# A change to a kernel

A Trainium2 kernel in raw Bass. Each change is traced through the code before it is run; then its result is given, and at the end why.

## The inputs

From the reference program:

~~~python
kernel_name = 'mk_perceiver_d2_seqx_r4_9baca3'
~~~

The reference program's inputs, by name, type and shape:

~~~text
x: float32 [1, 128, 256]
ctx_1024: float32 [1, 12544, 256]
mask_BxSxS2_bf1: bool [1, 128, 12544]
L0_xattn_Wq: float32 [256, 256]
L0_xattn_Wkv: float32 [256, 512]
L0_xattn_Wo: float32 [256, 256]
L0_attn_Wq: float32 [256, 768]
L0_attn_Wk: float32 [256, 768]
L0_attn_Wv: float32 [256, 1536]
L0_attn_Wg: float32 [256, 1536]
L0_attn_Wo: float32 [1536, 256]
L0_attn_conv_q: float32 [768, 4]
L0_attn_conv_k: float32 [768, 4]
L0_attn_conv_v: float32 [1536, 4]
L0_attn_Wgk: float32 [256, 12]
L0_attn_Wb: float32 [256, 12]
L0_attn_b_b: float32 [12]
L0_attn_A_log: float32 [12]
L0_attn_dt_bias: float32 [12]
L0_attn_g_norm_weight: float32 [128]
L0_ffn_router_w: float32 [8, 256]
L0_ffn_router_b: float32 [8]
L0_ffn_expert_w: float32 [8, 256, 256]
L0_ffn_expert_b: float32 [8, 256]
L1_xattn_Wq: float32 [256, 256]
L1_xattn_bq: float32 [256]
L1_xattn_Wk: float32 [256, 256]
L1_xattn_bk: float32 [256]
L1_xattn_Wv: float32 [256, 256]
L1_xattn_bv: float32 [256]
L1_attn_Wqkv: float32 [768, 256]
L1_attn_Wout: float32 [256, 256]
L1_attn_Wgate: float32 [256, 256]
L1_attn_bgate: float32 [256]
L1_attn_decay_param: float32 [16]
L1_ffn_Wg: float32 [256, 8]
L1_ffn_bg: float32 [8]
L1_ffn_We: float32 [8, 256, 256]
L1_ffn_be: float32 [8, 256]
~~~

## The kernel

This version passes the check below. Parts that the changes do not touch are left out, as marked.

~~~python
from contextlib import ExitStack
import concourse.bass as bass
from concourse import mybir
F32 = mybir.dt.float32
BF16 = mybir.dt.bfloat16
U8 = mybir.dt.uint8
ALU = mybir.AluOpType
ACT = mybir.ActivationFunctionType
AX = mybir.AxisListType
P = 128
D = 256
DC = D // P
M = 12544
CT = 7
CH = CT * P
HT = (4, 3)
HW = (HT[0] * P, HT[1] * P)
HO = (0, HW[0])
HCH = CH // 2
NCH = M // CH
# ... lines 21 to 23 left out
TWO_ONES = 1.0 + 127.0 / 65536.0
H0, D0 = 4, 64
S0 = D0 ** -0.5
H1, D1 = 16, 16
S1 = D1 ** -0.5
# ... lines 29 to 31 left out
NJ = len(K_TERM)
KROWS = NJ * D1
KONES = KROWS + 3
VW = H1 * (D1 + 1) + D1 - 1
NH, DK, DV = 12, 64, 128
# ... lines 37 to 46 left out
def build(nc, a, out):
# ... lines 48 to 50 left out
    def S(name):
        if name not in sems:
            sems[name] = nc.alloc_semaphore(name)
        return sems[name]
    def renew(keep):
# ... lines 56 to 58 left out
        with nc.Block() as block:
            @block.gpsimd
            def _(pool):
                pool.nop()
    def some(value):
        return not (isinstance(value, int) and value <= 0)
    def nth(name):
        counts[name] = counts.get(name, 0) + 1
        return counts[name]
    def bc(ap, axis, shape):
        return ap.unsqueeze(axis).to_broadcast(shape)
    def wcols(w, c=DC):
        return w.rearrange("(c p) n -> p c n", c=c)
    def sb(st, name, shape, dt=F32):
        return st.enter_context(nc.sbuf_tensor(name, shape, dt))
# ... lines 74 to 79 left out
    with ctx:
        psum = ctx.enter_context(nc.psum_tensor("bank", [P, 8, 512], F32))
        bank = [psum[:, i, :] for i in range(8)]
# ... lines 83 to 87 left out
        onesb = sb(keep, "onesb", [P, P], BF16)
# ... lines 89 to 92 left out
        half = sb(keep, "half", [P, 2])
# ... lines 94 to 106 left out
        def ln_pool(pool, tag):
            pool.wait_ge(S(tag + "_var"), 1)
            pool.tensor_scalar(rstd[:], mv[:, 1:2], LN_EPS, None, ALU.add).then_inc(S(tag + "_rstd"), 1)
# ... lines 110 to 117 left out
        def ln_act(act, tag, b):
            act.wait_ge(S(tag + "_xnT"), 1)
            act.copy(hT[:].rearrange("p k t -> p (k t)"), bank[b][:, 0:D]).then_inc(S(tag + "_hT"), 1)
# ... lines 121 to 169 left out
        l0 = ExitStack()
        SQ = 32
        QC = D * SQ // P
        HG = HCH // SQ
# ... lines 174 to 178 left out
        ctx0 = sb(l0, "ctx0", [P, 2, CH // SQ, QC])
        ctxT0 = sb(l0, "ctxT0", [P, DC, CH])
        kT0 = sb(l0, "kT0", [P, DC, CH])
        v0 = sb(l0, "v0", [P, 2, CT, H0, D0])
        mask0 = sb(l0, "mask0", [P, 2, CH], U8)
        pen0 = sb(l0, "pen0", [P, CH], BF16)
        gate0 = sb(l0, "gate0", [P, 2])
        sc0 = sb(l0, "sc0", [P, 2, H0, CH])
        mx0 = sb(l0, "mx0", [P, H0, 2])
        top0 = sb(l0, "top0", [P, H0])
        neg0 = sb(l0, "neg0", [P, H0])
# ... lines 190 to 196 stand in the diff
        kt3 = [sb(l0, f"kt3{half}", [P, 3, DC, HW[half]], BF16) for half in range(2)]
        raw1 = v0[:, 1].rearrange("p t h d -> p (t h d)")[:, 0:3 * DC * D].rearrange("p (w c d) -> p w c d", w=3, c=DC)
        kscr = [nc.dram_tensor(f"kscr{half}", (NCH, NJ, P, DC, HW[half]), BF16).ap() for half in range(2)]
# ... lines 200 to 205 stand in the diff
                eng.dma_start(tile[j * SQ:(j + 1) * SQ], rows[:, :, j * QC:(j + 1) * QC]).then_inc(S(name), 16)
        def load_context(eng, c, s):
# ... lines 208 to 213 stand in the diff
            rows = input_rows(m)
            for j in range(P // SQ):
                sp.dma_start(tile[j * SQ:(j + 1) * SQ], rows[j]).then_inc(S(name), 16)
        with nc.Block() as block:
            @block.sync
            def _(sp):
# ... lines 220 to 224 left out
            def _(pool):
# ... lines 226 to 236 left out
                pool.memset(v[:, :, 0:H1 * (D1 + 1)].rearrange("p t (h d) -> p t h d", h=H1)[:, :, :, D1],
                            1.0).then_inc(S("v1_ones"), 1)
                pool.memset(v[:, :, H1 * (D1 + 1):], 0.0).then_inc(S("v1_ones"), 1)
            @block.vector
# ... lines 241 to 246 stand in the diff
            @block.tensor
            def _(pe):
                pe.wait_ge(S("ident"), 2)
# ... lines 250 to 255 left out
                                        start=(k == 0), stop=(k == DC - 1))
                ins.then_inc(S("q0_psum"), 1)
            @block.scalar
# ... lines 259 to 272 stand in the diff
            return NKV * c + KVO.index(op) + 1
        def steps(eng, step, last):
            step(0, 0, 0)
            with eng.Fori(0, (NCH - 2) // 2) as i:
                step(i * 2 + 1, 1, i)
                step(i * 2 + 2, 0, i + 1)
            last(NCH - 1, 1, (NCH - 2) // 2)
        with nc.Block() as block:
            @block.gpsimd
            def _(pool):
                pool.tensor_copy(identb[:], ident[:]).then_inc(S("identb"), 1)
                pool.wait_ge(S("identb"), nth("identb"))
                pool.memset(onesb[:], 1.0).then_inc(S("onesb"), 1)
                pool.wait_ge(S("onesb"), nth("onesb"))
# ... lines 287 to 334 left out
            def _(sp):
                def load(c, s):
                    if some(4 * (c - 1)):
                        sp.wait_ge(S("ctxT0"), 4 * (c - 1))
# ... lines 339 to 347 left out
                def store_values(c):
                    sp.wait_ge(S("kvread0"), kv_done("V6", c))
# ... lines 350 to 374 left out
                for half in range(2):
                    sp.wait_ge(S(f"kscr{half}"), 48 * NCH)
                    sp.wait_ge(S(f"vscr_{half}"), 16 * NCH // 2)
            @block.tensor
            def _(pe):
                def kv_free(op, c):
                    i = KVO.index(op)
                    if some(NKV * c + i - 1):
                        pe.wait_ge(S("kvread0"), NKV * c + i - 1)
                def side(op, c, s, n):
                    k = int(op[1:])
                    if op[0] == "K":
# ... lines 387 to 389 left out
                        pe.wait_ge(S("ctxT0"), 4 * c + 2 * half + 2)
# ... lines 391 to 394 left out
                        ins.then_inc(S("kv0"), 1)
# ... lines 396 to 402 left out
                    elif op[0] == "J":
# ... lines 404 to 410 left out
                        ins.then_inc(S("kv0"), 1)
# ... lines 412 to 422 left out
                    elif op[0] == "V":
# ... lines 424 to 430 left out
                        ins.then_inc(S("kv0"), 1)
                def turn_exps(c, s, t):
                    pe.wait_ge(S("exp0"), 8 * c + (4 if (t + 1) * P <= HCH else 8))
                    if some(CT * c + t - 1):
                        pe.wait_ge(S("pT0"), CT * c + t - 1)
                    for h in range(H0):
                        ins = pe.transpose(bank[PT[(s + t) % 2]][:, h * P:(h + 1) * P],
                                           sc0[:, s, h, t * P:(t + 1) * P], ident[:])
                    ins.then_inc(S("pt0"), 1)
                def values(c, s, t):
                    pe.wait_ge(S("pT0"), CT * c + t + 1)
                    if t == 0:
                        if some(c):
                            pe.wait_ge(S("ots0"), c)
# ... lines 445 to 451 stand in the diff
                    pe.wait_ge(S("ots0"), c + 1)
                    pe.wait_ge(S("acc0"), 4 * c + 1)
                    for j in range(H0 // 2):
                        ins = pe.transpose(bank[OB][:, j * P:(j + 1) * P], ots0[:, j * P:(j + 1) * P], ident[:])
                    ins.then_inc(S("ob0"), 1)
# ... lines 457 to 472 stand in the diff
            @block.vector
            def _(dve):
# ... lines 475 to 488 stand in the diff
                        if k == 0:
                            dve.wait_ge(S("pen0"), c + 1)
                            if some(CT * (c - 1)):
                                dve.wait_ge(S("pt0"), CT * (c - 1))
                        dve.memset(gate0[:, k % 2:k % 2 + 1], 0.0)
                        dve.tensor_tensor_reduce(out=sc0[:, s, h, half * HCH:(half + 1) * HCH],
                                                 in0=bank[SX[k % 2]][:, 0:HCH],
                                                 in1=pen0[:, half * HCH:(half + 1) * HCH], scale=1.0,
                                                 scalar=LOWEST, op0=ALU.add, op1=ALU.max,
                                                 accum_out=mx0[:, h, half:half + 1]).then_inc(S("smread0"), 1)
                    elif op[0] == "W":
                        dve.wait_ge(S("raw1_in"), 144)
                        quarters = raw1.rearrange("p w c (i d) -> p w (c i) d", d=QC)
                        for i in range(DC):
                            for b in range(DC):
                                dve.transpose(WTk[:, i, b * P:(b + 1) * P].rearrange("p (d h) -> p h d", d=D1),
                                              quarters[:, 1, b * (P // SQ):(b + 1) * (P // SQ), i * SQ:(i + 1) * SQ]
                                              ).then_inc(S("WT1"), 1)
                            dve.transpose(Wv01[:, i, 1, :], quarters[:, 2, :, i * SQ:(i + 1) * SQ]).then_inc(S("WT1"), 1)
                    elif op[0] == "M":
                        running_maximum(dve, "0", c, s, mx0, top0, run0, 8, 2)
                        if some(8 * c):
                            dve.wait_ge(S("exp0"), 8 * c)
                        dve.tensor_scalar(neg0[:], run0[:, s], -1.0, None, ALU.mult).then_inc(S("neg0"), 1)
                        if some(c - 1):
                            dve.wait_ge(S("f0"), c - 1)
                        dve.tensor_tensor(dm0[:, s], run0[:, 1 - s], run0[:, s], ALU.subtract).then_inc(S("dm0"), 1)
                def read_out(c):
                    dve.wait_ge(S("pv0"), CT * (c + 1))
                    dve.wait_ge(S("acc0"), 4 * c + 1)
                    dve.tensor_copy(ots0[:], bank[OT][:, 0:H0 // 2 * P]).then_inc(S("ots0"), 1)
                def rescale(c, s):
                    dve.wait_ge(S("acc0"), 4 * c + 1)
                    dve.wait_ge(S("f0"), c + 1)
                    dve.tensor_tensor(acc0[:], acc0[:], bc(f0[:, s, :], 2, [P, H0, D0 + 1]), ALU.mult).then_inc(S("acc0"), 1)
                    for half in range(2):
                        dve.wait_ge(S("acc0"), 4 * c + 2 + half)
                        dve.tensor_tensor(acc0[:, :, D0], acc0[:, :, D0], den0[:, s, :, half],
                                          ALU.add).then_inc(S("acc0"), 1)
                    dve.wait_ge(S("ob0"), c + 1)
                    dve.tensor_tensor(acc0[:, :, 0:D0], acc0[:, :, 0:D0],
                                      bank[OB][:, 0:D].rearrange("p (h d) -> p h d", h=H0),
                                      ALU.add).then_inc(S("acc0"), 1)
                def penalty(c, s, n):
                    dve.wait_ge(S(f"mask0_{s}"), 16 * n + 16)
                    if some(8 * c):
                        dve.wait_ge(S("smread0"), 8 * c)
                    dve.tensor_scalar(pen0[:], mask0[:, s], MASKED, -MASKED, ALU.mult,
# ... lines 537 to 543 stand in the diff
                    for op in ALL0:
                        side(op, c + 1, 1 - s, n + s)
                        if op == "T1":
                            penalty(c + 1, 1 - s, n + s)
                        if op == "T2" and not (isinstance(c, int) and c == 0):
# ... lines 549 to 556 left out
            def _(act):
                def side(op, c, s, n):
                    k = int(op[1:])
                    if op[0] == "K":
                        half, b = k // 2, k % 2
                        act.wait_ge(S("kv0"), kv_done(op, c))
                        if some(8 * c):
                            act.wait_ge(S("sm0"), 8 * c)
                        act.copy(kT0[:, b, half * HCH:(half + 1) * HCH],
                                 bank[kv_bank(op, s)][:, 0:HCH]).then_inc(S("kvread0"), 1)
                    elif op[0] == "W":
                        act.wait_ge(S("WT1_psum"), 1)
                        act.copy(WTq[:].rearrange("p k o -> p (k o)"), bank[PT[0]]).then_inc(S("WT1"), 1)
                    elif op[0] == "J":
                        half, b = k // 2, k % 2
                        act.wait_ge(S("kv0"), kv_done(op, c))
                        if isinstance(c, int) and c == 0 and k == 0:
                            act.wait_ge(S("b1_in"), 48)
                        if some(4 * c + k - 1):
                            act.wait_ge(S("k31"), 4 * c + k - 1)
                        act.activation(kf[:, k % 2, 0:HW[half]], bank[kv_bank(op, s)][:, 0:HW[half]], ACT.Identity,
                                       bias=b1[:, 1, b:b + 1]).then_inc(S("kvread0"), 1)
                    elif op[0] == "V":
                        act.wait_ge(S("kv0"), kv_done(op, c))
                        if some(CT * (c - 1)):
                            act.wait_ge(S("pv0"), CT * (c - 1))
                        if k == 0:
                            if isinstance(c, int) and c == 0:
                                act.wait_ge(S("v1_ones"), 2)
                            if some(16 * n):
                                act.wait_ge(S(f"vscr_{s}"), 16 * n)
                        act.copy(v0[:, s, k], bank[kv_bank(op, s)][:, 0:D].rearrange("p (h d) -> p h d", h=H0))
                        act.copy(v1s[:, s, k, 0:H1 * (D1 + 1)].rearrange("p (h d) -> p h d", h=H1)[:, :, 0:D1],
                                 bank[kv_bank(op, s)][:, D:2 * D].rearrange("p (h d) -> p h d", h=H1)
                                 ).then_inc(S("kvread0"), 1)
                    elif op[0] == "E":
                        exps(c, s, 0, k)
                    elif op[0] == "F":
                        act.wait_ge(S("dm0"), c + 1)
                        act.activation(f0[:, s, :], dm0[:, s, :], ACT.Exp).then_inc(S("f0"), 1)
                def exps(c, s, half, h):
                    cols = slice(half * HCH, (half + 1) * HCH)
                    act.wait_ge(S("neg0"), c + 1)
                    act.activation(sc0[:, s, h, cols], sc0[:, s, h, cols], ACT.Exp, bias=neg0[:, h:h + 1],
# ... lines 601 to 621 stand in the diff
        gd = ExitStack()
        xpad = sb(gd, "xpad", [P, 2 * KB, P + TAPS - 1])
        cv = sb(gd, "cv", [P, CB, P])
# ... lines 625 to 636 left out
        R = sb(gd, "R", [P, NH, P])
# ... lines 638 to 642 left out
        X = sb(gd, "X", [P, NH, P])
# ... lines 644 to 665 left out
        with nc.Block() as block:
            @block.gpsimd
            def _(pool):
# ... lines 669 to 672 left out
                def add_taps(g):
# ... lines 674 to 676 left out
                    pool.tensor_tensor(c, t[3], t[2], ALU.add).then_inc(S("tapsum"), 1)
                    pool.wait_ge(S("tapsum"), nth("tapsum"))
                    pool.tensor_tensor(c, c, t[1], ALU.add).then_inc(S("tapsum"), 1)
                    pool.wait_ge(S("tapsum"), nth("tapsum"))
                    pool.tensor_tensor(c, c, t[0], ALU.add).then_inc(S("convp"), 1)
# ... lines 682 to 688 left out
                pool.tensor_tensor(DT[:], Ec[:], bc(tri[:], 1, [P, NH, P]), ALU.mult).then_inc(S("DT"), 1)
# ... lines 690 to 694 left out
                pool.tensor_tensor(sg[:], sg[:], bc(gnw[:], 1, [P, NH, DV]), ALU.mult).then_inc(S("sgw"), 1)
# ... lines 696 to 699 left out
            def _(dve):
# ... lines 701 to 704 left out
                dve.reciprocal(rd0[:], rd0[:]).then_inc(S("o0step"), 1)
# ... lines 706 to 709 left out
                dve.tensor_tensor(o3, acc0[:, :, 0:D0], bc(rd0[:], 2, [P, H0, D0]), ALU.mult).then_inc(S("o0"), 1)
                dve.wait_ge(S("o0"), nth("o0"))
                dve.wait_ge(S("x1_psum"), 1)
                dve.tensor_tensor(xres[:], xres[:], bank[6][:, 0:D], ALU.add).then_inc(S("x1"), 1)
# ... lines 714 to 716 left out
                dve.tensor_tensor(gz[:], bank[7][:, 0:2 * NH], gbias[:], ALU.add).then_inc(S("gstep"), 1)
# ... lines 718 to 737 left out
                dve.tensor_tensor(R[:], bc(tri[:], 1, [P, NH, P]), bc(gk[:], 2, [P, NH, P]), ALU.mult).then_inc(S("R"), 1)
# ... lines 739 to 784 left out
                            dve.tensor_tensor(X[:, hb(g)], X[:, hb(g)], b4(XB[g]), ALU.subtract).then_inc(S("X"), 1)
# ... lines 786 to 821 left out
            def _(act):
# ... lines 823 to 928 left out
            def _(pe):
# ... lines 930 to 1084 left out
        def experts(tag, router, router_rows, router_bias, expert_bias, top, last, loads=None, clears=None, turned=None):
# ... lines 1086 to 1110 left out
            with nc.Block() as block:
                @block.sync
                def _(sp):
# ... lines 1114 to 1126 left out
                def _(pool):
# ... lines 1128 to 1133 left out
                def _(pe):
# ... lines 1135 to 1172 left out
                def _(act):
# ... lines 1174 to 1180 left out
                    if router_rows:
                        act.wait_ge(S(n("rwT_psum")), 1)
                        act.copy(rwT[:].rearrange("p k e -> p (k e)"), bank[1][:, 0:DC * E]).then_inc(S(n("rwT")), 1)
# ... lines 1184 to 1191 left out
                    act.copy(wtT[:], bank[1][0:E, 0:P]).then_inc(S(n("wtT")), 1)
                @block.vector
                def _(dve):
# ... lines 1195 to 1197 left out
                    dve.tensor_tensor(lg[:], bank[2][:, 0:E], rb[:], ALU.add).then_inc(S(n("step")), 1)
                    dve.wait_ge(S(n("step")), nth(n("step")))
                    dve.tensor_reduce(best[:], lg[:], AX.X, ALU.max).then_inc(S(n("step")), 1)
# ... lines 1201 to 1204 left out
                    for r in range(top):
                        if r:
                            dve.scalar_tensor_tensor(out=lg[:], in0=pick[:], scalar=LOWEST, in1=lg[:], op0=ALU.mult,
                                                         op1=ALU.add).then_inc(S(n("step")), 1)
                            dve.wait_ge(S(n("step")), nth(n("step")))
                            dve.tensor_reduce(best[:], lg[:], AX.X, ALU.max).then_inc(S(n("step")), 1)
# ... lines 1211 to 1215 left out
                        dve.tensor_reduce(best[:], eq[:], AX.X, ALU.max).then_inc(S(n("step")), 1)
# ... lines 1217 to 1219 left out
                        if r:
                            dve.tensor_tensor(chosen[:], chosen[:], pick[:], ALU.add).then_inc(S(n("step")), 1)
# ... lines 1222 to 1228 left out
                    dve.tensor_reduce(total[:], ex[:] if top == 1 else wt[:], AX.X, ALU.add).then_inc(S(n("step")), 1)
                    dve.wait_ge(S(n("step")), nth(n("step")))
                    dve.reciprocal(total[:], total[:]).then_inc(S(n("step")), 1)
# ... lines 1232 to 1234 left out
                    for e in range(E):
                        dve.wait_ge(S(n("y")), e // 2 + 1)
                        dve.scalar_tensor_tensor(out=xres[:], in0=bank[(5, 6, 7, 0)[e // 2]][:, (e % 2) * D:(e % 2 + 1) * D],
                                                     scalar=wt[:, e:e + 1], in1=xres[:], op0=ALU.mult, op1=ALU.add).then_inc(S(n("step")), 1)
                        dve.wait_ge(S(n("step")), nth(n("step")))
                    dve.wait_ge(S(n("bias_psum")), 1)
                    dve.tensor_tensor(xres[:], xres[:], bank[2][:, 0:D], ALU.add).then_inc(S(n("x")), 1)
# ... lines 1242 to 1246 left out
        dec = sb(lw, "dec", [P, DC])
# ... lines 1248 to 1255 left out
        R1, PR = 3, 8
        qrows = sb(l1, "qrows", [KONES, 2, H1, P], BF16)
        krows = [sb(l1, f"krows{half}", [KONES, R1, H1, HW[half]], BF16) for half in range(2)]
# ... lines 1259 to 1263 left out
        HP = 32
        neg1 = sb(l1, "neg1", [P, H1])
        n31 = sb(l1, "n31", [P, 3, HP], BF16)
        n3T1 = sb(l1, "n3T1", [3 * HP, 2, P], BF16)
# ... lines 1268 to 1270 left out
        q3 = sb(l1, "q3", [P, 3, DC, P], BF16)
        qf = sb(l1, "qf", [P, DC, P])
        def gather(sp, c, half):
            sp.dma_start(krows[half][0:KROWS, c % R1].rearrange("r h m -> r (h m)"),
                         kscr[half][c].rearrange("j (d h) b m -> (j d) (h b m)", d=D1)
                         ).then_inc(S(f"krows{half}_{c % R1}"), 16)
        def fetch_values(sp, c):
            sp.dma_start(v1[:, c % R1].rearrange("p t w -> p (t w)"),
                         vscr[c].rearrange("p t w -> p (t w)")).then_inc(S(f"v1_{c % R1}"), 16)
        def l1_loads(sp):
# ... lines 1281 to 1284 left out
            for c in range(DC):
                sp.dma_start(dec[:, c:c + 1], dp[c].unsqueeze(1).to_broadcast([HL // DC, DL]).unsqueeze(2)
                             ).then_inc(S("dec_in"), 16)
# ... lines 1288 to 1296 stand in the diff
        def l1_clears(pool):
            pool.memset(n31[:], 0.0).then_inc(S("n31_zero"), 1)
            pool.memset(acc1[:], 0.0).then_inc(S("acc1"), 1)
            pool.memset(run1[:], LOWEST).then_inc(S("run1_lowest"), 1)
        renew(("ew0_in",))
        experts("moe0", a["L0_ffn_router_w"], True, a["L0_ffn_router_b"], a["L0_ffn_expert_b"], 1, False,
                l1_loads, l1_clears)
        SM1, ST1, OT1 = (0, 2), (4, 5, 6), 7
# ... lines 1305 to 1319 stand in the diff
                    if c > 0:
                        yield "R", c - 1, 0
                elif op == "M":
                    if c + 1 < NCH:
                        yield "M", c + 1, 0
# ... lines 1325 to 1330 left out
        SMSEQ = PRO1 + tuple(op for c in range(NCH) for t in range(CT) for k in range(SLOTS) for op in plan1(c, t, k)) + (("R", NCH - 1, 0),)
        SMPOS = {op: i for i, op in enumerate(SMSEQ)}
        def sm_bank(op):
            return SM1[SMPOS[op] % 2]
        def krow(h):
            return h % (P // D1) * DC + h // (P // D1)
# ... lines 1337 to 1347 stand in the diff
                sp.wait_ge(S("q3"), 3)
                sp.dma_start(qscr.rearrange("k (b p) q -> p (k b) q", b=DC),
                             q3[:].rearrange("p k b q -> p (k b) q")).then_inc(S("qscr"), 16)
                sp.wait_ge(S("qscr"), 16)
                for j in range(NJ):
                    sp.dma_start(qrows[j * D1:(j + 1) * D1, 0],
                                 qscr[Q_TERM[j]].rearrange("(h d) q -> d h q", d=D1)).then_inc(S("qrows_in"), 16)
                sp.wait_ge(S("qrows_in"), 16 * NJ)
                sp.dma_start(qrows[0:KROWS, 1], qrows[0:KROWS, 0]).then_inc(S("qrows_copy"), 16)
                gather(sp, 1, 0)
# ... lines 1358 to 1364 stand in the diff
                    if R1 <= c + 2 < NCH:
                        sp.wait_ge(S("st1"), UNITS * c)
# ... lines 1367 to 1374 stand in the diff
                    else:
                        late_weights(sp, c + 3 - NCH)
            @block.gpsimd
            def _(pool):
                def maximum(c):
# ... lines 1380 to 1384 left out
                    pool.tensor_scalar(n31[:, 0, 0:H1], run1[:, s], -1.0, None, ALU.mult).then_inc(S("maxstep1"), 1)
# ... lines 1386 to 1389 left out
                    pool.tensor_tensor(neg1[:], neg1[:], n31[:, 0, 0:H1], ALU.subtract).then_inc(S("maxstep1"), 1)
                    pool.wait_ge(S("maxstep1"), 4 * c + 3)
                    pool.tensor_copy(n31[:, 1, 0:H1], neg1[:]).then_inc(S("maxstep1"), 1)
                    pool.wait_ge(S("maxstep1"), 4 * c + 4)
                    pool.tensor_tensor(n31[:, 2, 0:H1], neg1[:], n31[:, 1, 0:H1], ALU.subtract).then_inc(S("n31"), 1)
                def rescale(c):
                    pool.wait_ge(S("acc1"), 2 * c + 1)
# ... lines 1397 to 1402 stand in the diff
                pool.affine_select(out=v, in_=v, compare_op=ALU.is_ge, fill=0.0, base=0,
                                              pattern=[[-DL, P // DL], [0, DL]], channel_multiplier=1).then_inc(S("blk16"), 1)
                pool.wait_ge(S("blk16"), nth("blk16"))
                pool.affine_select(out=v, in_=v, compare_op=ALU.is_ge, fill=0.0, base=DL - 1,
                                              pattern=[[DL, P // DL], [0, DL]], channel_multiplier=-1).then_inc(S("blk16"), 1)
                for c in range(NCH):
# ... lines 1409 to 1413 left out
            def _(pe):
                def sm_free(op):
                    i = SMPOS[op] - 2
                    if i >= 0:
                        kind, c, h = SMSEQ[i]
                        if kind == "S":
                            pe.wait_ge(S("smread1"), H1 * c + h + 1)
                        elif kind == "M":
                            pe.wait_ge(S("n3T1"), c + 1)
                        else:
                            pe.wait_ge(S("acc1"), 2 * c + 3)
                def score(c, h):
                    r, b = c % R1, sm_bank(("S", c, h))
                    if h == 0:
                        for half in range(2):
                            pe.wait_ge(S(f"krows{half}_{r}"), 16 * (c // R1 + 1))
# ... lines 1430 to 1439 left out
                def turn(c):
                    pe.wait_ge(S("ots1"), c + 1)
                    sm_free(("R", c, 0))
                    b = sm_bank(("R", c, 0))
                    for j in range(4):
                        ins = pe.transpose(bank[b][:, j * P:(j + 1) * P], ots1[:, j * P:(j + 1) * P], ident[:])
                    ins.then_inc(S("ob1"), 1)
                def side(kind, c, h):
                    if kind == "S":
                        score(c, h)
                    elif kind == "M":
                        turn_maximum(c)
                    else:
                        turn(c)
                def scores(c, u):
# ... lines 1455 to 1464 stand in the diff
                    cols = slice((t - half * HT[0]) * P, (t - half * HT[0] + 1) * P)
                    for i in range(GH):
                        h = GH * j + i
                        ins = pe.matmul(bank[ST1[g % 3]][:, i * P:(i + 1) * P], krows[half][:, c % R1, krow(h), cols],
                                        qrows[:, c % 2, h, :], start=True, stop=True)
                    ins.then_inc(S("st1"), 1)
                def values(c, u):
                    t, j, g = u // 4, u % 4, UNITS * c + u
                    pe.wait_ge(S("exp1"), g + 1)
                    if u == 0:
                        if some(c):
                            pe.wait_ge(S("ots1"), c)
                        pe.wait_ge(S(f"v1_{c % R1}"), 16 * (c // R1 + 1))
                    for i in range(GH):
                        h = GH * j + i
                        ins = pe.matmul(bank[OT1][32 * i:32 * i + 32, j * P:(j + 1) * P],
                                        v1[:, c % R1, t, h * (D1 + 1):h * (D1 + 1) + 32],
                                        p1[:, g % PR, i * P:(i + 1) * P],
                                        start=(u == 0), stop=(t == CT - 1), skip_group_check=True)
                    ins.then_inc(S("pv1"), 1)
# ... lines 1485 to 1520 left out
            def _(dve):
                def query():
                    dve.wait_ge(S("q1_psum"), 1)
                    for b in range(DC):
                        dve.tensor_scalar(qf[:, b], bank[5][:, b * P:(b + 1) * P], b1[:, 0, b:b + 1], S1,
                                                    ALU.add, ALU.mult).then_inc(S("qf"), 1)
                        dve.wait_ge(S("qf"), nth("qf"))
                    dve.tensor_copy(q3[:, 0], qf[:]).then_inc(S("q3"), 1)
                    dve.wait_ge(S("q3"), nth("q3"))
                    dve.tensor_tensor(qf[:], qf[:], q3[:, 0], ALU.subtract).then_inc(S("qf"), 1)
                    dve.wait_ge(S("qf"), nth("qf"))
                    dve.tensor_copy(q3[:, 1], qf[:]).then_inc(S("q3"), 1)
                    dve.wait_ge(S("q3"), nth("q3"))
                    dve.tensor_tensor(q3[:, 2], qf[:], q3[:, 1], ALU.subtract).then_inc(S("q3"), 1)
                    dve.wait_ge(S("q3"), nth("q3"))
                def largest(c, h):
                    b = sm_bank(("S", c, h))
                    dve.wait_ge(S("sm1"), H1 * c + h + 1)
                    dve.tensor_reduce(mx1[:, c % 2, h:h + 1],
                                      psum[:, b:b + 2, :].rearrange("p b n -> p (b n)")[:, 0:CH],
                                      AX.X, ALU.max).then_inc(S("smread1"), 1)
                def read_out(c):
                    dve.wait_ge(S("pv1"), UNITS * (c + 1))
# ... lines 1544 to 1546 left out
                def running(c):
                    s = c % 2
                    dve.wait_ge(S("smread1"), H1 * (c + 1))
# ... lines 1550 to 1552 left out
                def add_values(c):
                    dve.wait_ge(S("acc1"), 2 * c + 2)
                    dve.wait_ge(S("ob1"), c + 1)
                    dve.tensor_tensor(acc1[:], acc1[:],
                                      bank[sm_bank(("R", c, 0))].rearrange("p (h d) -> p h d", h=H1)[:, :, 0:D1 + 1],
                                      ALU.add).then_inc(S("acc1"), 1)
                def side(kind, c, h):
                    if kind == "S":
                        largest(c, h)
                        if h == H1 - 1:
                            running(c)
# ... lines 1564 to 1578 stand in the diff
                for c in range(NCH):
                    if some(c):
                        read_out(c - 1)
                    for t in range(CT):
                        for k in range(SLOTS):
                            for op in plan1(c, t, k):
                                side(*op)
                read_out(NCH - 1)
                add_values(NCH - 1)
            @block.scalar
            def _(act):
# ... lines 1590 to 1595 stand in the diff
                    g = UNITS * c + u
                    act.wait_ge(S("st1"), g + 1)
                    if some(g - PR + 1):
                        act.wait_ge(S("pv1"), g - PR + 1)
# ... lines 1600 to 1606 left out
                act.activation(dec[:], dec[:], ACT.Exp, scale=-1.0).then_inc(S("edec"), 1)
# ... lines 1608 to 1635 left out
        with nc.Block() as block:
            @block.gpsimd
            def _(pool):
                ln_pool(pool, "ln3")
            @block.vector
            def _(dve):
                dve.reciprocal(rd1[:], acc1[:, :, D1]).then_inc(S("lstep"), 1)
                dve.wait_ge(S("lstep"), nth("lstep"))
                o3 = o1[:].rearrange("p (h d) -> p h d", h=H1)
                dve.tensor_tensor(o3, acc1[:, :, 0:D1], bc(rd1[:], 2, [P, H1, D1]), ALU.mult).then_inc(S("lstep"), 1)
                dve.wait_ge(S("lstep"), nth("lstep"))
# ... lines 1647 to 1652 stand in the diff
                dve.wait_ge(S("eng"), 1)
                dve.scalar_tensor_tensor(out=q4, in0=b4(3), scalar=0.0, in1=ng[:], op0=ALU.max,
                                         op1=ALU.add).then_inc(S("phi"), 1)
                dve.wait_ge(S("phi"), 1)
                for c in range(DC):
                    d = dec[:, c:c + 1].to_broadcast([P, P])
                    dve.tensor_tensor_scan(scan[:, 2 + c], d, qkv[:, 2 + c], 0.0, ALU.mult, ALU.add).then_inc(S("lstep"), 1)
# ... lines 1660 to 1664 left out
                for c in range(DC):
                    d = dec[:, c:c + 1].to_broadcast([P, P])
                    dve.tensor_tensor_scan(scan[:, c], d, kvp[:, c], 0.0, ALU.mult, ALU.add).then_inc(S("lstep"), 1)
# ... lines 1668 to 1672 left out
                dve.reciprocal(rden[:], rden[:]).then_inc(S("rden"), 1)
# ... lines 1674 to 1681 left out
                dve.tensor_tensor(kvp[:], kvp[:], qkv[:, 4:6], ALU.add).then_inc(S("mixed"), 1)
                dve.wait_ge(S("x5_psum"), 1)
                dve.tensor_tensor(xres[:], xres[:], bank[5][:, 0:D], ALU.add).then_inc(S("x5"), 1)
                dve.wait_ge(S("x5"), nth("x5"))
            @block.scalar
            def _(act):
                def expert(i):
                    act.wait_ge(S("moe1eT_psum"), i + 1)
                    act.copy(eT1[:, :, i, :], bank[EB[i % 4]][:].rearrange("p (k o) -> p k o", k=DC)).then_inc(S("moe1eT"), 1)
# ... lines 1691 to 1694 left out
                act.copy(qkv[:, 4:6], bank[4][:, 0:D].rearrange("p (c t) -> p c t", c=2)).then_inc(S("vl"), 1)
# ... lines 1696 to 1706 left out
            def _(pe):
# ... lines 1708 to 1767 left out
~~~

## The check

Each version is built for the chip and then run in the instruction-level simulator with its race detector on. The run must end, and the outputs must be finite and agree with the reference within bounds. A version can fail by a data race, a semaphore race, a deadlock, NaN or inf, wrong values, a read of memory that it has not written, or a refusal by the build. The simulator fills memory that was never written with NaN and refuses most reads of bytes that still belong to an earlier tile.

## Change 1, to the kernel above

~~~diff
--- before.py
+++ after.py
@@ -190,7 +190,8 @@
         dm0 = sb(l0, "dm0", [P, 2, H0])
         f0 = sb(l0, "f0", [P, 2, H0])
         den0 = sb(l0, "den0", [P, 2, H0, 2])
-        pT0 = sb(l0, "pT0", [P, 2, H0 * P])
+        NPT = 4
+        pT0 = sb(l0, "pT0", [P, NPT, H0 * P])
         ots0 = sb(l0, "ots0", [P, H0 // 2 * P])
         v1s = sb(l0, "v1s", [P, 2, CT, VW])
         kf = sb(l0, "kf", [P, 2, HW[0]])
@@ -200,6 +201,15 @@
         vscr = nc.dram_tensor("vscr", (NCH, P, CT, VW), F32).ap()
         ctx_rows = a["ctx_1024"].rearrange("b m d -> (b m) d")
         mask_rows = a["mask_BxSxS2_bf1"].rearrange("b q m -> (b q) m")
+        SX, KV, PT, OT, OB = (0, 3), (1, 2), (4, 5), 6, 7
+        PLAN0 = (
+            "X0", "R", "X1", "T0", "T1", "X2", "T2", "T3", "K0", "K1", "P0", "P1", "X3", "K2", "K3", "S0", "S1", "X4", "J0",
+            "S2", "S3", "X5", "P2", "P3", "V0", "S4", "S5", "J1", "S6", "S7", "M0", "X6", "V1", "E0", "E1", "E2", "E3", "P4", "P5",
+            "V2", "V3", "J2", "V4", "V5", "P6", "V6", "F0", "J3")
+        ALL0 = tuple(op for op in PLAN0 if op[0] not in "XRP")
+        PRO0 = ALL0[0:8] + ("W0",) + ALL0[8:]
+        KVO = tuple(op for op in ALL0 if op[0] in "KJV")
+        NKV = len(KVO)
         def load_quarters(eng, tile, m, name):
             rows = m.rearrange("(i t) d -> t i d", t=SQ)
             for j in range(P // SQ):
@@ -208,6 +218,15 @@
             for half in range(2):
                 load_quarters(eng, ctx0[:, s, half * HG:(half + 1) * HG], ctx_rows[bass.ds(c * CH + half * HCH, HCH), :],
                               f"ctx0_{s}_{half}")
+        def turn_context(dve, k, c, s, n):
+            half, i = k // 2, k % 2
+            if i == 0:
+                dve.wait_ge(S(f"ctx0_{s}_{half}"), 64 * n + 64)
+            if k == 0 and some(NKV * c):
+                dve.wait_ge(S("kv0"), NKV * c)
+            groups = slice(half * HG, (half + 1) * HG)
+            dve.transpose(ctxT0[:, i, half * HCH:(half + 1) * HCH],
+                          ctx0[:, s, groups, i * SQ:(i + 1) * SQ]).then_inc(S("ctxT0"), 1)
         def input_rows(m):
             return m.rearrange("(j k c) o -> j c k o", k=DC, c=SQ)
         def load_permuted(sp, tile, m, name):
@@ -241,6 +260,8 @@
             def _(dve):
                 dve.wait_ge(S("x_in"), 16)
                 ln_dve(dve, "ln0")
+                for k in range(4):
+                    turn_context(dve, k, 0, 0, 0)
                 dve.wait_ge(S("q0_psum"), 1)
                 dve.tensor_scalar(q0[:].rearrange("p b q -> p (b q)"), bank[1][:, 0:D], S0, None,
                                   ALU.mult).then_inc(S("q0"), 1)
@@ -259,14 +280,6 @@
             def _(act):
                 load_context(act, 0, 0)
                 ln_act(act, "ln0", 0)
-        SX, KV, PT, OT, OB = (0, 3), (1, 2), (4, 5), 6, 7
-        PLAN0 = ((("T0", "T1"), ("T2", "T3")), (("K0", "K1"), ("K2", "K3")), (("S0", "S1"), ("J0", "S2", "S3")),
-                 (("V0", "S4", "S5"), ("J1", "S6", "S7", "M0")), (("V1", "E0", "E1", "E2", "E3"), ("V2", "V3")),
-                 (("J2",), ("V4", "V5")), (("V6", "F0"), ("J3",)))
-        ALL0 = tuple(op for before, after in PLAN0 for op in before + after)
-        PRO0 = ALL0[0:8] + ("W0",) + ALL0[8:]
-        KVO = tuple(op for op in ALL0 if op[0] in "KJV")
-        NKV = len(KVO)
         def kv_bank(op, s):
             return KV[(s + KVO.index(op)) % 2]
         def kv_done(op, c):
@@ -445,7 +458,7 @@
                     pe.wait_ge(S("kvread0"), kv_done(f"V{t}", c))
                     for h in range(H0):
                         ins = pe.matmul(bank[OT][h % 2 * D0:(h % 2 + 1) * D0, h // 2 * P:(h // 2 + 1) * P],
-                                        v0[:, s, t, h, :], pT0[:, (s + t) % 2, h * P:(h + 1) * P],
+                                        v0[:, s, t, h, :], pT0[:, t % NPT, h * P:(h + 1) * P],
                                         start=(t == 0 and h < 2), stop=(t == CT - 1), skip_group_check=True)
                     ins.then_inc(S("pv0"), 1)
                 def turn(c):
@@ -457,16 +470,16 @@
                 for op in PRO0:
                     side(op, 0, 0, 0)
                 def step(c, s, n, ahead=True):
-                    turn_exps(c, s, 0)
-                    if not (isinstance(c, int) and c == 0):
-                        turn(c - 1)
-                    for t in range(CT):
-                        if t + 1 < CT:
-                            turn_exps(c, s, t + 1)
-                        for op in PLAN0[t][0] if ahead else ():
-                            side(op, c + 1, 1 - s, n + s)
-                        values(c, s, t)
-                        for op in PLAN0[t][1] if ahead else ():
+                    for op in PLAN0:
+                        k = int(op[1:] or 0)
+                        if op[0] == "X":
+                            turn_exps(c, s, k)
+                        elif op[0] == "R":
+                            if not (isinstance(c, int) and c == 0):
+                                turn(c - 1)
+                        elif op[0] == "P":
+                            values(c, s, k)
+                        elif ahead:
                             side(op, c + 1, 1 - s, n + s)
                 steps(pe, step, lambda c, s, n: step(c, s, n, False))
                 turn(NCH - 1)
@@ -475,14 +488,7 @@
                 def side(op, c, s, n):
                     k = int(op[1:])
                     if op[0] == "T":
-                        half, i = k // 2, k % 2
-                        if i == 0:
-                            dve.wait_ge(S(f"ctx0_{s}_{half}"), 64 * n + 64)
-                        if k == 0 and some(NKV * c):
-                            dve.wait_ge(S("kv0"), NKV * c)
-                        groups = slice(half * HG, (half + 1) * HG)
-                        dve.transpose(ctxT0[:, i, half * HCH:(half + 1) * HCH],
-                                      ctx0[:, s, groups, i * SQ:(i + 1) * SQ]).then_inc(S("ctxT0"), 1)
+                        turn_context(dve, k, c, s, n)
                     elif op[0] == "S":
                         half, h = k // H0, k % H0
                         dve.wait_ge(S("sm0"), 8 * c + k + 1)
@@ -537,7 +543,8 @@
                                       ALU.add).then_inc(S("pen0"), 1)
                 penalty(0, 0, 0)
                 for op in PRO0:
-                    side(op, 0, 0, 0)
+                    if op[0] != "T":
+                        side(op, 0, 0, 0)
                 def step(c, s, n):
                     if not (isinstance(c, int) and c == 0):
                         read_out(c - 1)
@@ -601,21 +608,21 @@
                                    accum_out=den0[:, s, h, half:half + 1]).then_inc(S("exp0"), 1)
                 def take_exps(c, s, t):
                     act.wait_ge(S("pt0"), CT * c + t + 1)
-                    if some(CT * c + t - 1):
-                        act.wait_ge(S("pv0"), CT * c + t - 1)
-                    u = (s + t) % 2
-                    act.copy(pT0[:, u, :], bank[PT[u]][:]).then_inc(S("pT0"), 1)
+                    freed = CT * c + t - NPT + 1 if t >= NPT else CT * (c - 1) + min(t + NPT, CT - 1) + 1
+                    if some(freed):
+                        act.wait_ge(S("pv0"), freed)
+                    act.copy(pT0[:, t % NPT, :], bank[PT[(s + t) % 2]][:]).then_inc(S("pT0"), 1)
                 for op in PRO0:
                     side(op, 0, 0, 0)
                 def step(c, s, n, ahead=True):
-                    take_exps(c, s, 0)
-                    for t in range(CT):
-                        if t + 1 < CT:
-                            take_exps(c, s, t + 1)
-                        if t == 0:
-                            for h in range(H0):
-                                exps(c, s, 1, h)
-                        for op in PLAN0[t][0] + PLAN0[t][1] if ahead else ():
+                    for op in PLAN0:
+                        k = int(op[1:] or 0)
+                        if op[0] == "X":
+                            take_exps(c, s, k)
+                            if k == 1:
+                                for h in range(H0):
+                                    exps(c, s, 1, h)
+                        elif op[0] not in "RP" and ahead:
                             side(op, c + 1, 1 - s, n + s)
                 steps(act, step, lambda c, s, n: step(c, s, n, False))
         l0.close()
@@ -1288,9 +1295,6 @@
             sp.dma_start(bg[:], a["L1_attn_bgate"].rearrange("(c p) -> p c", c=DC),
                          allow_slow_non_contiguous=True).then_inc(S("bg_in"), 16)
             sp.dma_start(bv1[:], a["L1_xattn_bv"].partition_broadcast(P)).then_inc(S("bv1_in"), 16)
-            for half in range(2):
-                ones = krows[half][KROWS:KONES].rearrange("p s h m -> p (s h m)").rearrange("p (n m) -> p n m", m=P)
-                sp.dma_start(ones, bc(onesb[0:3, :], 1, [3, R1 * H1 * HW[half] // P, P])).then_inc(S("krows_ones"), 16)
             gather(sp, 0, 0)
             gather(sp, 0, 1)
             fetch_values(sp, 0)
@@ -1305,15 +1309,15 @@
         LB = (6, 7, 0, 1, 2)
         UNITS = CT * H1 // GH
         SLOTS = 3
-        SPLIT = 8
+        SPLIT = 7
         PLAN1 = (
-            (("S8",), ("S9",), ("R",)),
-            (("S10",), ("S11",), ("S12",)),
-            (("S13",), ("S14",), ("S15",)),
-            (("S0",), ("S1",), ()),
-            (("M",), ("S2",), ("S3",)),
-            (("S4",), ("S5",), ()),
-            (("S6",), ("S7",), ()))
+            (("S7",), ("S8",), ("R",)),
+            (("S9",), ("S10",), ("S11",)),
+            (("S12",), ("S13",), ("S14",)),
+            (("S15",), ("S0",), ()),
+            (("S1",), ("M",), ("S2",)),
+            (("S3",), ("S4",), ()),
+            (("S5",), ("S6",), ()))
         def plan1(c, t, k):
             for op in PLAN1[t][k]:
                 if op == "R":
@@ -1337,11 +1341,6 @@
         with nc.Block() as block:
             @block.sync
             def _(sp):
-                def rows(c):
-                    sp.wait_ge(S("n3T1"), c + 1)
-                    for k in range(3):
-                        sp.dma_start(qrows[KROWS + k:KROWS + k + 1, c % 2],
-                                     n3T1[k * HP:k * HP + H1, c % 2, :]).then_inc(S(f"mrow1_{c % 2}"), 16)
                 def late_weights(sp, part):
                     if part == 0:
                         sp.dma_start(ew[:], a["L1_ffn_We"].rearrange("e (c p) d -> p (e c) d", p=P)).then_inc(S("moe1ew_in"), 16)
@@ -1358,7 +1357,6 @@
                 gather(sp, 1, 1)
                 fetch_values(sp, 1)
                 gather(sp, 2, 0)
-                rows(0)
                 gather(sp, 2, 1)
                 fetch_values(sp, 2)
                 for c in range(NCH):
@@ -1367,8 +1365,6 @@
                         gather(sp, c + 2, 1)
                         sp.wait_ge(S("pv1"), UNITS * c)
                         fetch_values(sp, c + 2)
-                    if c + 1 < NCH:
-                        rows(c + 1)
                     if c + 3 < NCH:
                         sp.wait_ge(S("st1"), UNITS * c + HT[0] * 4)
                         gather(sp, c + 3, 0)
@@ -1397,6 +1393,11 @@
                     pool.wait_ge(S("f1"), c + 1)
                     pool.tensor_tensor(acc1[:], acc1[:], bc(f1[:, c % 2, :], 2, [P, H1, D1 + 1]), ALU.mult).then_inc(S("acc1"), 1)
                 ln_pool(pool, "ln2")
+                pool.wait_ge(S("q3"), 3)
+                for half in range(2):
+                    pool.memset(krows[half][KROWS:KONES].rearrange("p s h m -> p (s h m)").bitcast(F32),
+                                TWO_ONES).then_inc(S("krows_ones"), 1)
+                    pool.wait_ge(S("krows_ones"), half + 1)
                 pool.memset(blk16[:], 1.0).then_inc(S("blk16"), 1)
                 pool.wait_ge(S("blk16"), nth("blk16"))
                 v = blk16[:].rearrange("p (b u) -> p b u", u=DL)
@@ -1455,10 +1456,10 @@
                     t, j, g = u // 4, u % 4, UNITS * c + u
                     if u == 0:
                         if c == 0:
-                            pe.wait_ge(S("krows_ones"), 32)
+                            pe.wait_ge(S("krows_ones"), 2)
                         if c == 1:
                             pe.wait_ge(S("qrows_copy"), 16)
-                        pe.wait_ge(S(f"mrow1_{c % 2}"), 48 * (c // 2 + 1))
+                        pe.wait_ge(S(f"mrow1_{c % 2}"), 16 * (c // 2 + 1))
                     if some(g - 2):
                         pe.wait_ge(S("exp1"), g - 2)
                     half = t // HT[0]
@@ -1564,15 +1565,9 @@
                     elif kind == "R":
                         add_values(c)
                 ln_dve(dve, "ln2")
-                query()
                 dve.wait_ge(S("bv1_in"), 16)
                 dve.tensor_tensor(xres[:], xres[:], bv1[:], ALU.add).then_inc(S("x3"), 1)
-                dve.wait_ge(S("edec"), 1)
-                dve.tensor_scalar(dec[:], dec[:], 1.0, None, ALU.add).then_inc(S("decstep"), 1)
-                dve.wait_ge(S("decstep"), nth("decstep"))
-                dve.reciprocal(dec[:], dec[:]).then_inc(S("decstep"), 1)
-                dve.wait_ge(S("decstep"), nth("decstep"))
-                dve.tensor_scalar(dec[:], dec[:], 1e-8, None, ALU.max).then_inc(S("dec"), 1)
+                query()
                 dve.wait_ge(S("bg_in"), 16)
                 for op in PRO1:
                     side(*op)
@@ -1590,6 +1585,11 @@
                 def rows_of_maximum(c):
                     act.wait_ge(S("mt1"), c + 1)
                     act.copy(n3T1[:, c % 2, :], bankb[sm_bank(("M", c, 0))][0:3 * HP, 0:P]).then_inc(S("n3T1"), 1)
+                    act.wait_ge(S("n3T1"), c + 1)
+                    if some(c - 1):
+                        act.wait_ge(S("st1"), UNITS * (c - 1))
+                    act.dma_start(qrows[KROWS:KONES, c % 2],
+                                  n3T1[:, c % 2, :].rearrange("(k h) q -> k h q", h=HP)[:, 0:H1]).then_inc(S(f"mrow1_{c % 2}"), 16)
                     act.wait_ge(S("dm1"), c + 1)
                     act.activation(f1[:, c % 2, :], dm1[:, c % 2, :], ACT.Exp).then_inc(S("f1"), 1)
                 def softmax(c, u):
@@ -1647,6 +1647,13 @@
                 dve.tensor_tensor(xres[:], xres[:], o1[:], ALU.add).then_inc(S("lstep"), 1)
                 dve.wait_ge(S("lstep"), nth("lstep"))
                 ln_dve(dve, "ln3")
+                dve.wait_ge(S("edec"), 1)
+                dve.tensor_scalar(dec[:], dec[:], 1.0, None, ALU.add).then_inc(S("decstep"), 1)
+                dve.wait_ge(S("decstep"), nth("decstep"))
+                dve.reciprocal(dec[:], dec[:]).then_inc(S("decstep"), 1)
+                dve.wait_ge(S("decstep"), nth("decstep"))
+                dve.tensor_scalar(dec[:], dec[:], 1e-8, None, ALU.max).then_inc(S("dec"), 1)
+                dve.wait_ge(S("dec"), 1)
                 q4 = qkv[:, 0:4]
                 dve.wait_ge(S("qkv_psum"), 1)
                 dve.tensor_scalar(ng[:], b4(3), 0.0, None, ALU.min).then_inc(S("ng"), 1)
~~~

### Trace

1. Hunks in order.
 - pT0 grows to `NPT = 4` slots.
 - SX/KV/PT and a flat PLAN0 move up.
 - `turn_context` is factored out, and chunk 0's four calls go to the ln0 block on the vector queue.
 - `values` reads `t % NPT`.
 - The PE and ACT steps walk PLAN0; `take_exps` waits on a new `freed`.
 - The DMA of ones into krows becomes two Pool memsets.
 - PLAN1 and SPLIT shift to 7.
 - `rows` (three SP DMAs per chunk) becomes one ACT DMA; the mrow1 count goes 48 → 16.
 - `query` moves after x3; the dec arithmetic moves after ln3.

2. Space: pT0 goes from 2·512·4 = 4096 to 8192 bytes per partition. The printed l0 tiles come to roughly 115 KiB, but the resident weights are left out, so the total cannot be formed. The l1 krows alone take 49152 + 36864 bytes, so l0 does not look like the peak phase.

3. Does `turn_context` read ctx0 too early in the ln0 block? `load_context(act, 0, 0)` stands first on ACT there. Each half gets four DMAs of 16, and the wait is `64 * n + 64` = 64 with n = 0. The kv0 wait is skipped at c = 0 because `some(0)` is false. ctxT0 ends at 4, as when the prologue made it, and the vector prologue now skips "T". NKV is defined above the function. No second transpose of chunk 0 remains.

4. Slot reuse of pT0. For t = 4, 5, 6 the earlier users are t = 0, 1, 2 of the same chunk, and `freed` = 7c+1, 7c+2, 7c+3. For t = 0, 1, 2 they are t = 4, 5, 6 of chunk c−1: 7(c−1)+5, +6, +7. For t = 3 the last user is t = 3, and min(7, 6) = 6 asks for 7c, more than needed. At c = 0 the values are −2, −1, 0, 0, all skipped. At c = 1, t = 0 it is 5. Exact or conservative throughout.

5. Can the new order lock PE and ACT? X4 on PE wants pT0 ≥ 7c+3 (ACT's X2 copy), and X5 wants 7c+4 (the X3 copy, slot 3, pv0 ≥ 7c, met by last step's P6). ACT's X4 wants pv0 7c+1, and P0 precedes X3 on PE. ACT's X5 wants 7c+2 from P1, also earlier. ACT's X6 wants 7c+3 from P2, which PE issues before X6. X3 on PE wants exp0 ≥ 8c+8; ACT issues `exps(c, s, 1, h)` right after X1, before K0. The K/J/V order in KVO is the same fifteen names as before. No circular wait appears.

6. Other buffers under the new order. R still follows X0, and P0 waits ots0 ≥ c, given by `read_out(c-1)` at the head of the vector step. V's copy waits pv0 ≥ 7(c'−1), with c' = c+1, met by the preceding step. S0 overwrites sc0 only after pt0 ≥ 7(c'−1). PT bank parity (s+t)%2 agrees with 7c+t modulo 2, so the `CT * c + t - 1` wait still frees the bank.

7. krows ones: bf16 1.0 is 0x3F80, and 0x3F803F80 is 1 + 16256/2^23 = 1 + 127/65536 = TWO_ONES. Row lengths 3·16·512 and 3·16·384 are even. Gathers write partitions 0:KROWS, the memset KROWS:KONES, so they are disjoint. PE waits for 2, one increment per half, ordered by the Pool wait. The Pool gate q3 ≥ 3 needs `query`, which needs only rstd from Pool, given before. K_TERM is on a left-out line, so the start partition cannot be checked.

8. PLAN1: S7..S15, then S0..S6, covers sixteen heads, matching SPLIT = 7; S15 is at t = 3 slot 0, before M at t = 4 slot 1, so `running` precedes the maximum. `sm_bank` and `sm_free` follow SMPOS and adapt. How PRO1 and `plan1` use SPLIT is left out.

9. The ACT row DMA. It waits n3T1 ≥ c+1 for its own copy. Slot c%2 was last read by chunk c−2, finished at st1 = 28(c−1), which is the added wait; c = 1 skips it with no earlier reader in that slot. mrow1 gives 16 per use, and PE waits 16·(c//2+1). Overwriting n3T1 for c follows mt1, which follows PE's mrow1 wait for c−2. Ordering closes.

10. Is its source pattern sound? `n3T1[:, c % 2, :].rearrange("(k h) q -> k h q", h=HP)[:, 0:H1]` has k stepping 32 partitions and h one partition, in a non-leading dim. The Trainium skill's DMA page says such an SBUF-side pattern builds and runs on the chip, but takes the partition from dim 0 only, so the bytes come from the same partition's row beyond the tensor. Read flat, partition·row + element, it names partitions 32k+h, exactly the three old DMAs. The check is a simulation; whether it models the chip's reading here is not shown. This stays an open risk: it would be a foreign or unwritten read.

11. x3 before `query`: the xres add now follows ln2's reads on the same vector queue, without the q1_psum wait between. The next xres reader is in a later block.

12. dec: edec is raised by ACT in the earlier block and waited on by the vector queue after ln3. Each step waits on decstep, and `dve.wait_ge(S("dec"), 1)` precedes the scans. moe1ew_in likewise is raised in that earlier block for later use. Any left-out reader of dec in the earlier block cannot be seen.

13. Weighing: the slot counts, bank parity, queue orders and semaphore totals all close. The riskiest new access is the partition-split source of the ACT DMA; its ordering is closed by `act.wait_ge(S("n3T1"), c + 1)`, while its addressing is right if read flat. The chip's reading would bring a bad read, the first alternative. The forecast is a pass, with that reservation.

Verdict before the run: it passes the check (chance of passing: 69 in 100).

### Result

The version was refused by the build.

~~~text
AssertionError: Cannot rearrange SBTensorHandle or PSumTensorHandle across different partitions
  line 1772, in kernel: build(nc, args, result)
  line 1583, in build: @block.scalar
  line 1608, in _: rows_of_maximum(0)
  line 1592, in rows_of_maximum: n3T1[:, c % 2, :].rearrange("(k h) q -> k h q", h=HP)[:, 0:H1]).then_inc(S(f"mrow1_{c % 2}"), 16)
~~~

## Trying a fix

Step 10 named the faulty access: `n3T1[:, c % 2, :].rearrange("(k h) q -> k h q", h=HP)` splits the partition dimension. The build refuses it at line 1592, reached from `rows_of_maximum(0)` at 1608. Three plain slices must supply the rows, and `mrow1` must count 48 per chunk.

~~~diff
--- before.py
+++ after.py
@@ -1460,5 +1460,5 @@
                         if c == 1:
                             pe.wait_ge(S("qrows_copy"), 16)
-                        pe.wait_ge(S(f"mrow1_{c % 2}"), 16 * (c // 2 + 1))
+                        pe.wait_ge(S(f"mrow1_{c % 2}"), 48 * (c // 2 + 1))
                     if some(g - 2):
                         pe.wait_ge(S("exp1"), g - 2)
@@ -1589,6 +1589,7 @@
                     if some(c - 1):
                         act.wait_ge(S("st1"), UNITS * (c - 1))
-                    act.dma_start(qrows[KROWS:KONES, c % 2],
-                                  n3T1[:, c % 2, :].rearrange("(k h) q -> k h q", h=HP)[:, 0:H1]).then_inc(S(f"mrow1_{c % 2}"), 16)
+                    for k in range(3):
+                        act.dma_start(qrows[KROWS + k:KROWS + k + 1, c % 2],
+                                      n3T1[k * HP:k * HP + H1, c % 2, :]).then_inc(S(f"mrow1_{c % 2}"), 16)
                     act.wait_ge(S("dm1"), c + 1)
                     act.activation(f1[:, c % 2, :], dm1[:, c % 2, :], ACT.Exp).then_inc(S("f1"), 1)
~~~

Each source is now a plain partition slice, in the form that the passing kernel used on SP. Three increments of 16 match the wait for 48 per use of a slot, and the n3T1 and st1 waits order all three transfers. No space is added. The refusal came before the Pool memset through `bitcast(F32)`, the moved dec arithmetic and the new plans were fully checked, so a hidden second fault is the main risk. Chance of passing: 77 in 100.

The patched version passed the check.

The run confirms that the refusal came from the one view and that the patched version builds and passes in the simulator; it was not run on a chip. The patch cures the fault with plain slices. It gives up the merging: three DMAs and a count of 48 again, still on the ACT queue behind the `st1` wait. No other printed view splits an on-chip tile's partitions. The memset, plan and dec hunks passed along with it, none tested alone.

## Why change 1 failed

The deciding rule comes from the message: this builder lets no SBUF or PSUM handle be rearranged across partitions. It stops while the instruction is being constructed, so no wait, count or schedule takes part. The Trainium skill's DMA page has the related rule that the partition comes from dim 0 only. Before the change, `rows` kept to it by slicing `n3T1[k * HP:k * HP + H1, c % 2, :]` once for each k.

On a chip. The build refuses this version, so no program exists and nothing reaches a chip.

The trace in hindsight. Step 10 reached the right expression and went wrong in closing it. It saw that h steps one partition in a non-leading dimension, and then asked only how the simulator and the chip would address the bytes. It took the view to be buildable, leaning on the skill page's statement that such a pattern builds. Step 13 then ranked a bad read as the alternative and never a refusal.

The printed code gave a hint. The removed `rows` issued one DMA per k with plain partition slices. Printed rearranges of on-chip tiles, such as `krows[half][KROWS:KONES].rearrange("p s h m -> p (s h m)")`, keep `p` whole; those that split or merge the leading axis, such as `"j (d h) b m -> (j d) (h b m)"` on `kscr`, act on DRAM tensors.

Step 9's ordering argument concerns an instruction that was never built. Its `st1` and `n3T1` waits stand in the patched version, where they precede three DMAs, and its 16 per use became 48. The slot arithmetic of step 4 recounts correctly, and the patch does not touch those lines.

To carry over. When a change adds a `rearrange` of an SBUF or PSUM tensor handle in raw Bass (the message's SBTensorHandle or PSumTensorHandle), for instance to merge several per-partition-group DMAs into one, check whether the view regroups the partition axis; this builder refuses that. The same kind of view on a DRAM tensor is allowed.
